# A change to a kernel

A Trainium2 kernel in raw Bass. Each change is traced through the code before it is run; then its result is given, and at the end why.

## The inputs

From the reference program:

~~~python
kernel_name = 'mk_flamingo_gated_d1_seqx_r8_9073a9'
~~~

The reference program's inputs, by name, type and shape:

~~~text
x: float32 [32, 64, 512]
ctx_4096: float32 [32, 64, 512]
g_xattn: float32 [1]
g_ffn: float32 [1]
L0_xattn_Wq: float32 [4096, 512]
L0_xattn_Wk: float32 [1024, 512]
L0_xattn_Wv: float32 [1024, 512]
L0_xattn_Wd: float32 [512, 4096]
L0_ffn_gate_w: float32 [1792, 512]
L0_ffn_gate_su: float32 [1792, 4]
L0_ffn_gate_sv: float32 [4, 512]
L0_ffn_up_w: float32 [1792, 512]
L0_ffn_up_su: float32 [1792, 4]
L0_ffn_up_sv: float32 [4, 512]
L0_ffn_down_w: float32 [512, 1792]
L0_ffn_down_su: float32 [512, 4]
L0_ffn_down_sv: float32 [4, 1792]
~~~

## The kernel

This version passes the check below. Parts that the changes do not touch are left out, as marked.

~~~python
from contextlib import ExitStack
import concourse.bass as bass
from concourse import mybir
F32 = mybir.dt.float32
F32R = mybir.dt.float32r
ALU = mybir.AluOpType
ACT = mybir.ActivationFunctionType
AX = mybir.AxisListType
P = 128
B, S, D = 32, 64, 512
T = B * S
TT = T // P
KC = D // P
HKV, G, DK = 8, 4, 128
C = 256
NCH = T // C
# ... lines 17 to 24 stand in the diff
R = 4
SCALE = float(DK) ** -0.5
MASKED = -3.0e38
EPS = 1e-5
NB = 2
BT = T // (2 * NB)
NHP = HKV * G // 2
NV, NK = NCH, HKV // 2
Q0 = NV + NK
NQ = Q0 + NB * NHP
NW = NQ - NV
# ... lines 36 to 39 left out
def flamingo(nc, es, x, ctx_t, g_xattn, g_ffn, w1, wq, wd, wf, sf_l, sf_r, out):
    base = 16512
    def at(kib, name, shape, dt=F32):
        return nc.alloc_sbuf_tensor_at(name, shape, dt, offset=base + int(kib * 1024))
    def sem(name):
        return es.enter_context(nc.semaphore(name))
    def f32(ap):
        return ap.bitcast(F32)
    def f32r(ap):
        return ap.bitcast(F32R)
    kd = nc.dram_tensor("k_scratch", [HKV, NCH, P, C], F32).ap()
    vd = nc.dram_tensor("v_scratch", [HKV, NCH, P, CT, DK], F32).ap()
# ... lines 52 to 59 stand in the diff
    bn = at(1.34375, "bn", [P, 2, 6])
    moments = at(1.40625, "moments", [P, 2, 2])
    veps = at(1.46875, "veps", [P, 2])
# ... lines 63 to 72 stand in the diff
    xb = at(11, "xb", [P, 8, 2, P])
    xc = [at(23, "xc0", [P, 4, 2, 7, 2, P], F32R), at(79, "xc1", [P, 4, 2, 7, 2, P], F32R)]
    wv_raw = at(23, "wv_raw", [P, 2 * KC, 512])
    c_hi = [at(39, "c_hi0", [P, KC, C], F32R), at(43, "c_hi1", [P, KC, C], F32R)]
    c_lo = [at(193, "c_lo0", [P, KC, C], F32R), at(197, "c_lo1", [P, KC, C], F32R)]
    c_first = at(47, "c_first", [P, KC, C])
    c_raw = [at(163, "c_raw0", [P, KC, C]), at(167, "c_raw1", [P, KC, C])]
# ... lines 80 to 107 left out
    q_sb = [at(3, "q_sb0", [P, 2, CB, 2, S]), at(7, "q_sb1", [P, 2, CB, 2, S])]
    X = at(23, "X", [P, TT, D])
    wd_raw = at(55, "wd_raw", [P, G, D])
    wd_hi = [at(63, "wd_hi0", [P, G, D], F32R), at(147, "wd_hi1", [P, G, D], F32R)]
# ... lines 112 to 119 stand in the diff
    xn2 = at(135, "xn2", [P, 2, D])
    xn2_cols = at(135, "xn2_cols", [P, 2, D], F32R)
# ... lines 122 to 132 left out
    d_hi = [at(kib, f"d_hi{n}", [P, 2, BT], F32R) for n, kib in enumerate((3, 168, 135))]
    d_lo = [at(kib, f"d_lo{n}", [P, 2, BT], F32R) for n, kib in enumerate((7, 73, 139))]
    f1 = at(11, "f1", [P, BT])
# ... lines 136 to 142 stand in the diff
    d_c = [sem(f"d_cb{n}") for n in range(2)]
# ... lines 144 to 155 left out
    g_const, g_pow, c_split, v_c0 = sem("g_const"), sem("g_pow"), sem("c_split"), sem("v_c0")
    v_c1 = sem("v_c1")
    g_t, g_s, g_wa, g_wd, g_xn = sem("g_t"), sem("g_s"), sem("g_wa"), sem("g_wd"), sem("g_xn")
# ... lines 159 to 163 left out
    p_st, p_o, p_y = sem("p_st"), sem("p_o"), sem("p_y")
    p_f = {n: sem(f"p_f{n}") for n in range(1, 8)}
    p_yf, p_xt2 = sem("p_yf"), sem("p_xt2")
    a_c0, a_chi, a_k, a_w1, a_tanh = sem("a_c0"), sem("a_chi"), sem("a_k"), sem("a_w1"), sem("a_tanh")
    a_xn2 = sem("a_xn2")
# ... lines 169 to 183 stand in the diff
    v_f1, v_f2, v_f21, v_f12, v_m, v_d, v_yf = (sem("v_f1"), sem("v_f2"), sem("v_f21"), sem("v_f12"), sem("v_m"),
                                                sem("v_d"), sem("v_yf"))
    LOADS = [0, 1, 2, 3, *range(1, NCH)]
    E_GAP = (NV - 1, NV)
    E_AT = {q: m for m, q in enumerate(q for q in range(NQ) if q not in E_GAP)}
    E_MOVE = E_AT[NV + 1]
    STATS = {q: m for m, q in enumerate((0, 3, 5, 7, 11, 15, 19, 23))}
# ... lines 191 to 220 left out
    def o_buffer(u):
        return 2 if u == 1 else u % 2
    def last_unit(m):
        return NU // 2 * (m // 4) + NU // 2 - 4 + m % 4
    NPAIR = NU // 2
# ... lines 226 to 233 left out
    def output_before(i):
# ... lines 235 to 247 stand in the diff
    COLUMNS1, SPLIT1 = ({p + n: m for p, m in ROWS1.items()} for n in range(1, 3))
    ROWS2 = {0: 4, 3: 5, 6: 6, 9: 7}
    COLUMNS2 = {2: 4, 5: 5, 8: 6, 12: 7}
    F_FIRST = NPAIR - 2
# ... lines 252 to 259 left out
    def _(sp):
# ... lines 261 to 334 left out
        def load_q_k(u):
            g, c = second(u)
            last = (c // 4) * NHP + 2 * g + 1
# ... lines 338 to 390 left out
        for q in range(NQ):
# ... lines 392 to 411 left out
            if q == Q0 + NHP + 8:
                sp.wait_ge(v_xlo, 8)
                for n in range(4):
                    sp.wait_ge(d_ko[n], 16 * NCH // 2)
# ... lines 416 to 431 left out
        for p in range(3, NPAIR):
            u = 2 * p
            load_v(u - 2)
            load_v(u - 1)
# ... lines 436 to 443 stand in the diff
                load_wd(p // 2 + 1)
            if p == NPAIR - 4:
                sp.wait_ge(d_eo, 16 * NP)
                for n in range(2):
                    sp.wait_ge(d_qo[n], 16 * NB * NHP // 2)
# ... lines 449 to 455 stand in the diff
            if n >= 2:
                load_down(n - 1)
            if n == NJ + 2:
                sp.wait_ge(v_yf, 8 * NJ)
                sp.dma_start(out[:TT // 2].rearrange("n p d -> p n d"), X[:, :TT // 2, :]).then_inc(d_out, 16)
        load_down(NF - 1)
        for k in range(8):
            sp.wait_ge(v_yf, 8 * (NF - 1) - 3 + k + 1)
            t = ffn_tile(NF - 1, k)
            sp.dma_start(out[t], X[:, t, :]).then_inc(d_out, 16)
        sp.wait_ge(d_out, 16 * 9)
    @block.tensor
    def _(pe):
        def three_pass(to, pairs, start=True, stop=True, onto=False):
            n = 0
            for (ah, al), (bh, bl) in pairs:
                for a, b in ((ah, bh), (ah, bl), (al, bh)):
                    last = pe.matmul(to, a, b, start=(start and n == 0), stop=(stop and n == 3 * len(pairs) - 1),
                                     skip_group_check=onto)
                    n += 1
            return last
        def keys(c):
# ... lines 478 to 481 left out
            for h in range(HKV):
# ... lines 483 to 489 left out
                if c == 0 and h == 0:
# ... lines 491 to 493 left out
                    last = three_pass(to, pairs[2:], start=False)
                else:
                    last = three_pass(to, pairs)
                if h % 2:
                    last.then_inc(p_k, 1)
        def columns(m):
            for p in range(2):
# ... lines 501 to 503 left out
                for k in range(KC):
                    last = pe.transpose(f32r(bank[4 + p][:, k * P:(k + 1) * P]), x_cols[:, p, k * P:(k + 1) * P],
# ... lines 506 to 516 left out
        def product(q, n, to, a, b, onto=False):
# ... lines 518 to 528 left out
        def quad(q):
            if q == 0:
                pe.wait_ge(v_wvl, 7)
                pe.wait_ge(a_k, 4 * NCH // 2 - 3)
# ... lines 533 to 537 left out
            else:
                pe.wait_ge(a_wa, 3 * (q - NV + 1))
                pe.wait_ge(g_wa, 3 * (q - NV + 1))
# ... lines 541 to 546 left out
            else:
                pe.wait_ge(a_k, 4 * NCH // 2 - 2)
            product(q, 6, 1, 4, 4)
            if q:
                pe.wait_ge(v_c12, q)
            else:
                pe.wait_ge(a_k, 4 * NCH // 2 - 1)
            product(q, 5, 2, 3, 3)
            if q in COLUMNS:
                columns(COLUMNS[q])
            if q:
                pe.wait_ge(v_c21, q)
            else:
                pe.wait_ge(a_k, 4 * NCH // 2)
# ... lines 561 to 568 stand in the diff
                effective(E_AT[q])
            pe.wait_ge(a_s5, q + 1)
            product(q, 3, 2, 6, 2, onto=True)
# ... lines 572 to 623 stand in the diff
                pe.wait_ge(v_t2, NQ)
            elif i == 1:
                pe.wait_ge(a_c11, NQ)
            elif i < 4:
                pe.wait_ge(v_y, i - 1)
            elif i < 2 * NU - 5 and i % 4 == 1:
                pe.wait_ge(v_turn, min((i + 7) // 2, NU - 2) + 1)
            elif i < 2 * NU - 5:
                pe.wait_ge(v_y, output_before(i) + 1)
            three_pass(bank[output_bank(i)][:, :],
                       [((o_hi[ob][:, e, t * P:(t + 1) * P], o_lo[o_buffer(u)][:, e, t * P:(t + 1) * P]),
                         (wd_hi[par][:, e, :], wd_lo[par][:, e, :])) for e in range(G)]).then_inc(p_y, 1)
        def columns2(m, banks):
            for p in range(2):
# ... lines 638 to 641 left out
                for k in range(KC):
                    last = pe.transpose(f32r(bank[banks[p]][:, k * P:(k + 1) * P]), xn2_cols[:, p, k * P:(k + 1) * P],
                                        ident_r[:, :])
                last.then_inc(p_xt2, 1)
        for q in range(NQ):
            if q == NQ - 3:
                scores(0)
                scores(1)
            if q == NQ - 1:
# ... lines 651 to 661 stand in the diff
            weighted_values(u - 4)
            weighted_values(u - 3)
            scores(u)
            scores(u + 1)
            output(2 * u - 9)
# ... lines 667 to 673 stand in the diff
        weighted_values(NU - 3)
        for i in range(2 * NU - 9, 2 * NU - 5):
            output(i)
        weighted_values(NU - 2)
        weighted_values(NU - 1)
        output(2 * NU - 5)
        def ffn_product(n, number, to, a, b, onto=False):
            blk = n // NJ
            lo = x2_lo_last[:, :, 0] if blk == 1 and b == 6 else x2_lo[blk][:, :, b]
# ... lines 683 to 718 left out
        def down(n):
# ... lines 720 to 724 left out
            for k in range(8):
                half, cols = k // 4, slice(k % 4 * P, (k % 4 + 1) * P)
# ... lines 727 to 755 left out
    def _(a):
# ... lines 757 to 799 left out
        def apply1(m):
            a.wait_ge(g_nm, m + 1)
            for p in range(2):
                a.activation(x_st[:, p, :], x_st[:, p, :], ACT.Identity, bias=shift[:, p:p + 1],
                             scale=rstd[:, p:p + 1]).then_inc(a_xn, 1)
# ... lines 805 to 813 left out
        def x_hi(m):
# ... lines 815 to 821 left out
            a.activation(xc[m // 4][:, m % 4, 0, :, :, :], xb[:, 1:8, :, :], ACT.Copy).then_inc(a_xhi, 1)
        def left_hi(w):
            p, raw, sums = w % 2, w_raw[w_buffer(w)], ws[w_buffer(w)]
            a.wait_ge(d_wq[p], 16 * (w // 2 + 1))
            if w == 0:
                a.wait_ge(g_cl, 3 * NCH)
# ... lines 828 to 831 left out
            a.activation(wa_hi[p][:, 0:2, :, :].rearrange("p n k d -> p (n k d)"), raw[:, 0, :],
                         ACT.Copy).then_inc(a_wa, 1)
            a.activation(wa_hi[p][:, 2, :, :].rearrange("p k d -> p (k d)"), raw[:, 1, D // 2:],
                         ACT.Copy).then_inc(a_wa, 1)
            a.wait_ge(g_s, 4 * (w + 1))
            a.activation(wa_hi[p][:, 3:7, :, :], sums[:, :, :, :], ACT.Copy).then_inc(a_wa, 1)
        def lr_hi(m):
# ... lines 839 to 841 left out
            a.activation(el[:, :], el_raw[m >= E_MOVE][:, :], ACT.Copy).then_inc(a_lr, 1)
            a.activation(er[:, :], er_raw[m >= E_MOVE][:, :], ACT.Copy).then_inc(a_lr, 1)
        def quad(q):
            w = q - NV
            if -1 <= w < NW - 1 and q < NQ - 1:
                left_hi(w + 1)
            a.wait_ge(p_p[1], q + 1)
# ... lines 849 to 866 stand in the diff
                x_columns(COLUMNS[q])
# ... lines 868 to 876 left out
            a.activation(result(q, 0, 0), split(q, bank[0][:, :]), ACT.Copy).then_inc(a_c11, 1)
            if q + 2 < NCH:
# ... lines 879 to 881 left out
            if q in APPLY:
# ... lines 883 to 889 stand in the diff
                if k >= 2:
                    a.wait_ge(p_y, 8 * (k - 1))
                if k == 1:
# ... lines 893 to 923 stand in the diff
                a.wait_ge(p_xt2, 2 * m)
            for p in range(2):
                a.activation(xn2[:, p, :], X[:, 2 * m + p, :], ACT.Identity, bias=shift[:, p:p + 1],
                             scale=rstd[:, p:p + 1]).then_inc(a_xn2, 1)
        def x2_columns(m, banks):
# ... lines 929 to 931 left out
            a.activation(xb2[:, 1:3, :, :], bank[banks[0]][:, :].rearrange("p (n k t) -> p n k t", n=2, k=2),
                         ACT.Copy).then_inc(a_xt2, 1)
            a.wait_ge(p_xt2, 2 * m + 2)
            a.activation(xb2[:, 0:4:3, :, :], bank[banks[1]][:, :].rearrange("p (n k t) -> p n k t", n=2, k=2),
                         ACT.Copy).then_inc(a_xt2, 1)
        def x2_hi_of(m):
# ... lines 938 to 946 left out
            a.activation(x2_hi[blk][:, s].rearrange("p n k t -> p (n k) t"),
                         xb2[:, 1:8, :, :].rearrange("p n k t -> p (n k) t"), ACT.Copy).then_inc(a_x2hi, 1)
# ... lines 949 to 977 left out
        def scaled(k):
# ... lines 979 to 987 left out
            a.activation((f1, ft1, ft2)[k - 5][:, :], bank[down_bank(n, k)][:, :], ACT.Copy,
                         scale=tg[:, 1:2]).then_inc(a_yf, 1)
# ... lines 990 to 1023 left out
        a.activation(c_hi[0][:, :2, :], c_first[:, :2, :], ACT.Copy).then_inc(a_c0, 1)
        for n in range(HKV):
            if n == 1:
                a.wait_ge(d_c1, 16)
                a.activation(c_hi[0][:, 2:, :], c_first[:, 2:, :], ACT.Copy).then_inc(a_chi, 1)
            a.wait_ge(d_w1[n // 2 + 1 if n else 0], 16)
            a.activation(wk_hi[:, n, :, :].rearrange("p k d -> p (k d)"), wk_raw[:, n, :], ACT.Copy).then_inc(a_w1, 1)
# ... lines 1031 to 1035 left out
        a.activation(tg[:, :], graw[:, :], ACT.Tanh).then_inc(a_tanh, 1)
# ... lines 1037 to 1041 left out
        for q in range(NQ):
            quad(q)
            if q in WD_FIRST:
# ... lines 1045 to 1059 stand in the diff
            if p in WD_EARLY:
                k, heads = WD_EARLY[p]
                for e in heads:
                    output_hi(k, e)
            if p in SPLIT1:
                x2_hi_of(SPLIT1[p])
# ... lines 1066 to 1081 stand in the diff
        for u in range(NU - 4, NU):
            out_hi(u)
# ... lines 1084 to 1086 left out
    def _(v):
        def c0_lo(half):
            part = slice(2 * half, 2 * half + 2)
            v.wait_ge(a_chi if half else a_c0, 1)
            v.tensor_tensor(c_lo[0][:, part, :], c_first[:, part, :], f32(c_hi[0][:, part, :]),
                            ALU.subtract).then_inc(v_c1 if half else v_c0, 1)
        def wv_sums():
# ... lines 1094 to 1098 left out
            v.tensor_tensor(wvs[:, 0], a21, a22, ALU.add).then_inc(v_ws, 1)
# ... lines 1100 to 1135 left out
        def effective(m):
# ... lines 1137 to 1140 left out
            v.tensor_tensor(e_eff[:, :], bank[7][:, :], e_raw[m >= E_MOVE][:, :], ALU.mult).then_inc(v_e, 1)
        def quad(q):
            w = q - NV
            if q:
                v.wait_ge(v_c12, q)
            v.wait_ge(p_p[6], q + 1)
            v.wait_ge(a_s1, q + 1)
            v.tensor_tensor(t1[:, :], bank[1][:, :], s1[:, :], ALU.add).then_inc(v_t1, 1)
# ... lines 1149 to 1153 left out
                ln_moments(APPLY[q])
            if q - 1 in X_SPLIT:
# ... lines 1156 to 1179 stand in the diff
                v.wait_ge(d_vo[V_BUFFER[q]], 16 * v_stored(q))
# ... lines 1181 to 1186 left out
            v.tensor_tensor(result(q, 1, 1), split(q, t2[:, :]), split(q, s5[:, :]), ALU.add).then_inc(v_c22, 1)
            v.wait_ge(p_p[4], q + 1)
            v.tensor_tensor(result(q, 1, 0), split(q, t2[:, :]), split(q, bank[3][:, :]),
                            ALU.subtract).then_inc(v_c21, 1)
            v.wait_ge(p_p[3], q + 1)
            v.tensor_tensor(result(q, 0, 1), split(q, bank[2][:, :]), split(q, t1[:, :]), ALU.add).then_inc(v_c12, 1)
            if q in E_AT and q < NQ - 2:
# ... lines 1194 to 1196 left out
            if q in STATS and q in X_SPLIT:
# ... lines 1198 to 1244 stand in the diff
            if i == 0:
                v.wait_ge(d_X, 32)
            if i == NU:
                v.wait_ge(d_X, 64)
            to = X[:, CT * second(u)[1] + t, :]
            v.scalar_tensor_tensor(to, bank[output_bank(i)][:, :], tg[:, 0:1], to, ALU.mult, ALU.add).then_inc(v_y, 1)
# ... lines 1251 to 1258 left out
        def x2_sums(m):
            n = 4 * (m - 4)
            v.wait_ge(a_xt2, 2 * m + 2)
# ... lines 1262 to 1267 left out
        def x2_lo_of(m, last=False):
# ... lines 1269 to 1282 left out
        def gated(n):
# ... lines 1284 to 1286 left out
            v.tensor_tensor(ft2[:, :], bank[1][:, :], f1[:, :], ALU.add).then_inc(v_f2, 1)
# ... lines 1288 to 1291 left out
            v.tensor_tensor(bank[0][:, :], bank[0][:, :], f1[:, :], ALU.mult).then_inc(v_m, 1)
# ... lines 1293 to 1295 left out
            v.tensor_tensor(bank[2][:, :], bank[2][:, :], ft1[:, :], ALU.add).then_inc(v_f12, 1)
        def d_lo_of(n, half):
            v.wait_ge(a_d, 2 * n + half + 1)
# ... lines 1299 to 1302 left out
        def gated_second(n):
            v.wait_ge(a_silu, 2 * n + 2)
            v.wait_ge(g_c22, n + 1)
            v.tensor_tensor(bank[2][:, :], bank[2][:, :], f5[:, :], ALU.mult).then_inc(v_m, 1)
        def add_ffn(n, tiles):
            for k in tiles:
# ... lines 1309 to 1311 left out
                to = X[:, ffn_tile(n, k), :]
                v.scalar_tensor_tensor(to, bank[down_bank(n, k)][:, :], tg[:, 1:2], to, ALU.mult, ALU.add).then_inc(v_yf, 1)
        v.wait_ge(g_const, 6)
# ... lines 1315 to 1321 stand in the diff
                c0_lo(1)
# ... lines 1323 to 1328 left out
        for q in range(NQ):
            if q == NQ - 3:
                turned(0)
                turned(1)
            if q == NQ - 1:
# ... lines 1334 to 1354 stand in the diff
            inverse(p - 1)
# ... lines 1356 to 1373 stand in the diff
                ln_moments(8 + ROWS1[p])
# ... lines 1375 to 1382 stand in the diff
            add_to_x(i)
        out_lo(NU - 2)
        out_lo(NU - 1)
        add_to_x(2 * NU - 5)
        for n in range(NF):
# ... lines 1388 to 1403 left out
            else:
# ... lines 1405 to 1407 left out
                for i in range(2 * NU - 4, 2 * NU):
                    add_to_x(i)
# ... lines 1410 to 1413 left out
        add_ffn(NF - 1, range(8))
# ... lines 1415 to 1428 stand in the diff
                g.wait_ge(p_k, 4 * (c - 1))
# ... lines 1430 to 1475 left out
        def left_sums(w):
            raw, sums = w_raw[w_buffer(w)], ws[w_buffer(w)]
# ... lines 1478 to 1487 left out
            g.tensor_tensor(to[0], a21, a22, ALU.add).then_inc(g_s, 1)
# ... lines 1489 to 1493 left out
        def left_lo(w):
            p, raw, sums = w % 2, w_raw[w_buffer(w)], ws[w_buffer(w)]
            raws = (raw[:, 0, :], raw[:, 1, D // 2:], sums[:, :, :, :].rearrange("p n k d -> p (n k d)"))
            for n, (part, raw) in enumerate(zip((slice(0, 2), slice(2, 3), slice(3, 7)), raws)):
                g.wait_ge(a_wa, 3 * w + n + 1)
                g.tensor_tensor(wa_lo[p][:, part, :, :].rearrange("p n k d -> p (n k d)"), raw,
                                f32(wa_hi[p][:, part, :, :]).rearrange("p n k d -> p (n k d)"),
                                ALU.subtract).then_inc(g_wa, 1)
        def output_lo(h, e):
# ... lines 1503 to 1525 stand in the diff
                g.wait_ge(p_xt2, 2 * m)
            for p in range(2):
                g.tensor_scalar(xn2[:, p, :], X[:, 2 * m + p, :], moments[:, p, 0:1], rstd[:, p:p + 1], ALU.subtract,
                                ALU.mult).then_inc(g_xn, 1)
        def x2_sums(m):
            g.wait_ge(a_xt2, 2 * m + 2)
# ... lines 1532 to 1537 left out
        def ffn_left_sums(n):
# ... lines 1539 to 1545 left out
            g.tensor_tensor(to[0], a21, a22, ALU.add).then_inc(g_fs, 1)
# ... lines 1547 to 1584 left out
        def add_scaled(k):
            to = X[:, ffn_tile(NF - 2, k), :]
            g.wait_ge(a_yf, k - 4)
            g.tensor_tensor(to, to, (f1, ft1, ft2)[k - 5][:, :], ALU.add).then_inc(g_yf, 1)
# ... lines 1589 to 1594 left out
        c_combinations_lo(1)
# ... lines 1596 to 1605 stand in the diff
                ln_pow(APPLY[q])
            if q + 2 < NCH:
                c_combinations_lo(q + 2)
            if 0 <= w + 1 < NW:
# ... lines 1610 to 1618 left out
            if q in WD_FIRST:
# ... lines 1620 to 1649 stand in the diff
                    output_lo(k, e)
            if p in COLUMNS1:
                x2_sums(COLUMNS1[p])
            if p in ROWS1:
                ln_pow(8 + ROWS1[p])
            if p == F_FIRST:
# ... lines 1656 to 1663 stand in the diff
            add_scaled(k)
def kernel(**inputs):
# ... lines 1666 to 1669 left out
    K4 = lambda w: w.reshape(KC, P, -1)
    wk = K4(a["L0_xattn_Wk"].T).reshape(KC, P, HKV, DK).transpose(2, 1, 0, 3).reshape(HKV, P, D)
# ... lines 1672 to 1678 stand in the diff
    su, sv = ({n: a[f"L0_ffn_{n}_{x}"] for n in ("gate", "up", "down")} for x in ("su", "sv"))
    left, right = np.zeros((NJ, 3, 4, 32, P), np.float32), np.zeros((NJ, 3, 4, 32, KC, P), np.float32)
    for n, name in enumerate(("gate", "up", "down")):
        for s in range(KC):
            rows = slice(R * s, R * s + R)
            at_j = (su if name != "down" else {"down": sv["down"].T})[name].T.reshape(R, NJ, P).transpose(1, 0, 2)
# ... lines 1685 to 1700 left out
~~~

## The check

Each version is built for the chip and then run in the instruction-level simulator with its race detector on. The run must end, and the outputs must be finite and agree with the reference within bounds. A version can fail by a data race, a semaphore race, a deadlock, NaN or inf, wrong values, a read of memory that it has not written, or a refusal by the build. The simulator fills memory that was never written with NaN and refuses most reads of bytes that still belong to an earlier tile.

## Change 1, to the kernel above

~~~diff
--- before.py
+++ after.py
@@ -17,8 +17,9 @@
 CB = C // S
 CT = C // P
 NU = HKV * NCH
-NR = 2 * CT * G
 HS = S // 2
+NR = 2 * G
+LR = S + HS
 I = 1792
 NJ = I // P
 NP = 3 * NJ
@@ -52,8 +53,8 @@
     qd = nc.dram_tensor("q_scratch", [HKV, NCH, P, 2, CB, 2, S], F32).ap()
     ed = nc.dram_tensor("ffn_eff_scratch", [NP, P, D], F32).ap()
     ident = at(0, "ident", [P, P])
-    mask3 = at(0.5, "mask3", [P, 3, S])
-    mask = at(1.75, "mask", [P, S])
+    mask4 = at(0.5, "mask4", [P, 4, HS])
+    mask = at(1.75, "mask", [P, HS])
     tg = at(1.25, "tg", [P, 2])
     graw = at(1.28125, "graw", [P, 2])
     neg_half = at(1.3125, "neg_half", [P, 2])
@@ -63,10 +64,8 @@
     neg_mean = at(1.4375, "neg_mean", [P, 2])
     rstd = at(1.5, "rstd", [P, 2])
     shift = at(1.625, "shift", [P, 2])
-    own_max, other_max, row_max, own_sum, other_sum, row_sum = (
-        at(0.5 + n / 8, name, [P, 2, NR]) for n, name in enumerate((
-            "own_max", "other_max", "row_max", "own_sum", "other_sum", "row_sum")))
-    row_inv = at(207.5, "row_inv", [P, 2, NR])
+    row_max, row_sum = (at(0.5 + n / 8, name, [P, NR, 2]) for n, name in enumerate(("row_max", "row_sum")))
+    row_inv = at(207.5, "row_inv", [P, NR, 2])
     x_st = at(3, "x_st", [P, 2, D])
     x_cols = at(3, "x_cols", [P, 2, D], F32R)
     ident_r = at(2.5, "ident_r", [P, P], F32R)
@@ -112,8 +111,8 @@
     wd_lo = [at(71, "wd_lo0", [P, G, D], F32R), at(155, "wd_lo1", [P, G, D], F32R)]
     k_sb = [at(11, "k_sb0", [P, C]), at(12, "k_sb1", [P, C])]
     v_sb = [at(13, "v_sb0", [P, CT, DK]), at(14, "v_sb1", [P, CT, DK])]
-    prob = [at(kib, f"prob{n}", [P, NR, HS]) for n, kib in enumerate((15, 203, 197, 199, 39, 41, 43))]
-    pt = [at(17, "pt0", [P, CT, G * S]), at(205, "pt1", [P, CT, G * S]), at(45, "pt2", [P, CT, G * S])]
+    prob = [at(kib, f"prob{n}", [P, NR, LR]) for n, kib in enumerate((15, 197, 39, 42))]
+    pt = [at(kib, f"pt{n}", [P, NR, LR]) for n, kib in enumerate((200, 203, 45, 48))]
     o_hi = [at(163, "o_hi0", [P, G, C], F32R), at(171, "o_hi1", [P, G, C], F32R)]
     o_lo = [at(167, "o_lo0", [P, G, C], F32R), at(19, "o_lo1", [P, G, C], F32R),
             at(135, "o_lo2", [P, G, C], F32R)]
@@ -136,7 +135,8 @@
     f5 = at(13, "f5", [P, BT])
     ft1 = at(15, "ft1", [P, BT])
     ft2 = at(17, "ft2", [P, BT])
-    bank = [es.enter_context(nc.psum_tensor(f"bank{i}", [P, 512], F32)) for i in range(8)]
+    banks = es.enter_context(nc.psum_tensor("bank", [P, 8, 512], F32))
+    bank = [banks[:, i, :] for i in range(8)]
     W1_PARTS = [(0, 1), (1, 2)] + [(n, n + 2) for n in range(2, HKV + 2 * KC, 2)]
     d_w1 = [sem(f"d_w1_{n}") for n in range(len(W1_PARTS))]
     d_c0, d_c1, d_g, d_x = sem("d_c0"), sem("d_c1"), sem("d_g"), sem("d_x")
@@ -169,15 +169,13 @@
     a_xt, a_xhi, a_wa, a_s1, a_s5, a_c11 = (sem("a_xt"), sem("a_xhi"), sem("a_wa"), sem("a_s1"), sem("a_s5"),
                                             sem("a_c11"))
     a_lr, a_wd, a_exp, a_o, a_xt2 = sem("a_lr"), sem("a_wd"), sem("a_exp"), sem("a_o"), sem("a_xt2")
-    a_mx, a_sx = sem("a_mx"), sem("a_sx")
     a_x2hi, a_fw, a_dn, a_f1, a_f5, a_silu, a_d = (sem("a_x2hi"), sem("a_fw"), sem("a_dn"), sem("a_f1"),
                                                    sem("a_f5"), sem("a_silu"), sem("a_d"))
     v_const, v_wk, v_ident = sem("v_const"), sem("v_wk"), sem("v_ident")
     v_bn, v_ln, v_eps, v_xn, v_xlo = sem("v_bn"), sem("v_ln"), sem("v_eps"), sem("v_xn"), sem("v_xlo")
     v_t1, v_t2, v_c22, v_c21, v_c12 = sem("v_t1"), sem("v_t2"), sem("v_c22"), sem("v_c21"), sem("v_c12")
     v_lr, v_e = sem("v_lr"), sem("v_e")
-    v_turn, v_max, v_mt, v_sum, v_tot, v_inv, v_pt = (sem("v_turn"), sem("v_max"), sem("v_mt"), sem("v_sum"),
-                                                    sem("v_tot"), sem("v_inv"), sem("v_pt"))
+    v_turn, v_max, v_sum, v_inv, v_pt = sem("v_turn"), sem("v_max"), sem("v_sum"), sem("v_inv"), sem("v_pt")
     g_mask, g_sub, g_p = sem("g_mask"), sem("g_sub"), sem("g_p")
     v_o, v_y, v_x2s, v_x2lo = sem("v_o"), sem("v_y"), sem("v_x2s"), sem("v_x2lo")
     a_yf, g_yf = sem("a_yf"), sem("g_yf")
@@ -235,13 +233,15 @@
         n = 3 * (i // 4) + (0, 0, 1, 2)[i % 4] - 2
         return 4 * (n // 3) + (0, 2, 3)[n % 3]
     def score_bank(u):
-        return 5 if u in (1, 3) else 6 + u % 2
-    def prob_of(u):
-        return prob[u % 4 if u >= 4 or u == 0 else 3 + u]
-    def pt_of(u):
-        return pt[2 if u == 1 else u % 2]
+        return 5 if u in (1, 3) else u - 2 if u in (4, 5) else 6 + u % 2
+    def prob_of(p):
+        return prob[p % 2 if p >= 2 else 2 + p]
+    def pt_of(p):
+        return pt[p % 2 if p >= 2 else 2 + p]
     def value_bank(u):
-        return 6 if u in (1, NU - 1) else 2 if u % 2 else 4
+        return 4 if u < 2 or u >= NU - 2 else 2
+    def value_columns(u):
+        return slice(u % 2 * G * S, (u % 2 + 1) * G * S)
     WD_LATE = {2 * k: (k, (0, 1)) for k in range(2, NWD)}
     WD_EARLY = {2 * k + 1: (k, (0, 1, 2, 3) if k == 1 else (2, 3)) for k in range(1, NWD)}
     ROWS1 = {18 + 3 * m: m for m in range(4)}
@@ -436,8 +436,8 @@
             for n in range(u + 2, min(u + 4, NU)):
                 load_q_k(n)
             if p == 4:
-                sp.wait_ge(v_pt, 4)
-                sp.wait_ge(p_o, 2)
+                sp.wait_ge(v_pt, 2)
+                sp.wait_ge(p_o, 4)
                 load_X(2)
                 load_X(3)
             if p % 2 == 1 and p // 2 + 1 < NWD:
@@ -449,7 +449,7 @@
                 load_f(0)
         load_v(NU - 2)
         load_v(NU - 1)
-        sp.wait_ge(v_pt, NU)
+        sp.wait_ge(v_pt, NPAIR)
         load_down(0)
         for n in range(1, NF):
             load_f(n)
@@ -561,8 +561,6 @@
             product(q, 4, 3, 2, 6)
             pe.wait_ge(a_s1, q + 1)
             product(q, 2, 0, 1, 1, onto=True)
-            if q == NQ - 1:
-                weighted_values(0)
             pe.wait_ge(v_t1, q + 1)
             product(q, 7, 1, 5, 5, onto=True)
             if q in E_AT:
@@ -572,52 +570,58 @@
         def scores(u):
             pe.wait_ge(d_q[u % 2], 16 * (u // 2 + 1))
             pe.wait_ge(d_k[u % 2], 16 * (u // 2 + 1))
-            if u >= 2:
-                pe.wait_ge(v_turn, u - 1)
             if u == 1:
                 pe.wait_ge(a_xt, 16)
-            if u in (4, 5):
-                pe.wait_ge(v_o, 4)
+            if u in (2, 3):
+                pe.wait_ge(v_turn, u - 1)
+            if u == 4:
+                pe.wait_ge(v_c12, NQ)
+            if u == 5:
+                pe.wait_ge(v_c21, NQ)
+            if u in (6, 7):
+                pe.wait_ge(v_o, 2)
+            if u >= 8:
+                pe.wait_ge(v_turn, u - 1)
             if u >= 8 and u % 2 == 0:
                 pe.wait_ge(v_y, 2 * u - 10)
-            for t in range(CT):
-                for b in range(2):
-                    cb = 2 * t + b
-                    last = pe.matmul(bank[score_bank(u)][b * S:(b + 1) * S, t * 256:(t + 1) * 256],
-                                     k_sb[u % 2][:, cb * S:(cb + 1) * S],
-                                     q_sb[u % 2][:, :, cb, :, :].rearrange("p a e s -> p a (e s)"),
-                                     start=True, stop=True)
+            columns = bank[score_bank(u)][:, :G * LR].rearrange("p (a e s) -> p a e s", a=2, e=2)
+            for half in range(2):
+                for b in range(CB):
+                    rows = slice(b * HS, (b + 1) * HS)
+                    last = pe.matmul(columns[rows, :, :, S:] if half else columns[rows, :, :, :S],
+                                     k_sb[u % 2][:, half * P + b * HS:half * P + (b + 1) * HS],
+                                     q_sb[u % 2][:, :, b, :, half * HS:], start=True, stop=True)
             last.then_inc(p_st, 1)
         def weighted_values(u):
-            pe.wait_ge(v_pt, u + 1)
+            pe.wait_ge(v_pt, u // 2 + 1)
             pe.wait_ge(d_v[u % 2], 16 * (u // 2 + 1))
             if u == 0:
                 pe.wait_ge(v_turn, 4)
-            elif u == 1:
-                pe.wait_ge(v_turn, 3)
                 pe.wait_ge(v_e, NP)
-            elif u == 3:
-                pe.wait_ge(v_c12, NQ)
-                pe.wait_ge(v_c21, NQ)
-            elif u == NU - 1:
+            elif u == 2:
+                pe.wait_ge(v_turn, 6)
+            if u >= 2:
+                pe.wait_ge(v_o, u - 1)
+            if u == NU - 2:
                 pe.wait_ge(v_turn, NU)
                 pe.wait_ge(v_y, 2 * NU - 6)
-            else:
-                pe.wait_ge(v_o, 2 * u - 2)
-            if u % 2 and (u + 1) // 2 in COLUMNS1:
-                pe.wait_ge(a_xt2, 2 * COLUMNS1[(u + 1) // 2] + 2)
-            for t in range(CT):
-                for b in range(2):
-                    rows = slice(b * S, (b + 1) * S)
-                    last = pe.matmul(bank[value_bank(u) + b][:, t * 256:(t + 1) * 256], v_sb[u % 2][rows, t, :],
-                                     pt_of(u)[rows, t, :], start=True, stop=True)
+            if u % 2 == 0 and u // 2 + 1 in COLUMNS1:
+                pe.wait_ge(a_xt2, 2 * COLUMNS1[u // 2 + 1] + 2)
+            turned = pt_of(u // 2)[:, u % 2 * G:(u % 2 + 1) * G, :]
+            for half in range(2):
+                for b in range(CB):
+                    rows = slice(b * HS, (b + 1) * HS)
+                    to = bank[value_bank(u) + b][:, value_columns(u)].rearrange("p (e s) -> p e s", e=G)
+                    last = pe.matmul(to[:, :, half * HS:], v_sb[u % 2][rows, half, :],
+                                     turned[rows, :, S:] if half else turned[rows, :, :S],
+                                     start=not half, stop=bool(half), skip_group_check=True)
             last.then_inc(p_o, 1)
         def output(i):
             u, t = i // 2, i % 2
             par, ob = (u // 4) % 2, u % 2
             if t == 0:
-                pe.wait_ge(a_o, 2 * u + 2)
-                pe.wait_ge(v_o, 2 * u + 2)
+                pe.wait_ge(a_o, u + 1)
+                pe.wait_ge(v_o, NU if u == NU - 2 else u + 1)
                 pe.wait_ge(g_wd, 4 * (u // 4) + 4)
                 pe.wait_ge(a_wd, 4 * (u // 4) + 4)
             if i == 0:
@@ -651,11 +655,12 @@
                 scores(2)
                 scores(3)
             quad(q)
+        weighted_values(0)
         weighted_values(1)
+        scores(4)
+        scores(5)
         output(0)
         output(1)
-        scores(4)
-        scores(5)
         output(2)
         for p in range(3, NPAIR):
             u = 2 * p
@@ -667,7 +672,7 @@
             output(2 * u - 8)
             output(2 * u - 7)
             if p in COLUMNS1:
-                pe.wait_ge(v_o, 2 * u - 4)
+                pe.wait_ge(v_o, u - 2)
                 columns2(COLUMNS1[p], (2, 3))
             output(2 * u - 6)
         weighted_values(NU - 4)
@@ -849,18 +854,12 @@
             if q:
                 a.wait_ge(v_t2, q)
             a.activation(s1[:, :], bank[0][:, :], ACT.Copy).then_inc(a_s1, 1)
-            if q == NQ - 1:
-                other_sums(0)
             if q == 0:
                 lr_hi(0)
             a.wait_ge(p_p[5], q + 1)
             if q:
                 a.wait_ge(v_c22, q)
             a.activation(s5[:, :], bank[2][:, :], ACT.Copy).then_inc(a_s5, 1)
-            if q == NQ - 2:
-                other_maxima(0)
-            if q == NQ - 1:
-                other_maxima(1)
             if q in X_SPLIT:
                 x_hi(X_SPLIT[q])
             if q in COLUMNS:
@@ -883,7 +882,6 @@
                 apply1(APPLY[q])
             if q == NQ - 2:
                 exponentials(0)
-                exponentials(1)
         def output_hi(k, e):
             if e == 0:
                 a.wait_ge(d_wd, 16 * (k + 1))
@@ -893,31 +891,16 @@
                     a.wait_ge(p_p[3], NQ)
                     a.wait_ge(v_e, NP)
             a.activation(wd_hi[k % 2][:, e, :], wd_raw[:, e, :], ACT.Copy).then_inc(a_wd, 1)
-        def other_maxima(p):
-            a.wait_ge(v_max, 2 * p + 2)
-            if p:
-                a.wait_ge(v_mt, p)
-            for n in range(4):
-                a.activation(other_max[(n ^ 1) * HS:(n ^ 1) * HS + HS, :, :], own_max[n * HS:n * HS + HS, :, :],
-                             ACT.Copy).then_inc(a_mx, 1)
-        def other_sums(p):
-            a.wait_ge(v_sum, 2 * p + 2)
-            if p:
-                a.wait_ge(v_tot, p)
-            for n in range(4):
-                a.activation(other_sum[(n ^ 1) * HS:(n ^ 1) * HS + HS, :, :], own_sum[n * HS:n * HS + HS, :, :],
-                             ACT.Copy).then_inc(a_sx, 1)
-        def exponentials(u):
-            a.wait_ge(g_sub, u + 1)
-            a.activation(prob_of(u)[:, :, :], prob_of(u)[:, :, :], ACT.Exp, scale=SCALE).then_inc(a_exp, 1)
+        def exponentials(p):
+            a.wait_ge(g_sub, 2 * p + 2)
+            a.activation(prob_of(p)[:, :, :], prob_of(p)[:, :, :], ACT.Exp, scale=SCALE).then_inc(a_exp, 1)
         def out_hi(u):
             a.wait_ge(p_o, u + 1)
             if u >= 2:
                 a.wait_ge(p_y, 2 * u - 2)
-            for b in range(2):
-                a.activation(o_hi[u % 2][:, :, :].rearrange("p e (t b s) -> p b t e s", t=CT, b=2)[:, b],
-                             bank[value_bank(u) + b][:, :].rearrange("p (t e s) -> p t e s", t=CT, e=G),
-                             ACT.Copy).then_inc(a_o, 1)
+            a.activation(o_hi[u % 2][:, :, :].rearrange("p e (b s) -> p b e s", b=CB),
+                         banks[:, value_bank(u):value_bank(u) + CB, value_columns(u)].rearrange(
+                             "p b (e s) -> p b e s", e=G), ACT.Copy).then_inc(a_o, 1)
         def apply2(m):
             a.wait_ge(g_nm, 8 + m + 1)
             if m:
@@ -1045,15 +1028,10 @@
                 if q == WD_FIRST[0]:
                     a.wait_ge(p_p[3], Q0 + NHP)
                 output_hi(0, q - WD_FIRST[0])
+        exponentials(1)
         out_hi(0)
+        out_hi(1)
         exponentials(2)
-        exponentials(3)
-        out_hi(1)
-        other_sums(1)
-        other_maxima(2)
-        exponentials(4)
-        exponentials(5)
-        other_sums(2)
         for p in range(3, NPAIR):
             u = 2 * p
             out_hi(u - 4)
@@ -1066,16 +1044,13 @@
             out_hi(u - 3)
             if p in COLUMNS1:
                 apply2(COLUMNS1[p])
-            other_maxima(p)
             if p in WD_LATE:
                 k, heads = WD_LATE[p]
                 for e in heads:
                     output_hi(k, e)
-            exponentials(u)
-            exponentials(u + 1)
+            exponentials(p)
             if p in COLUMNS1:
                 x2_columns(COLUMNS1[p], (2, 3))
-            other_sums(p)
             if p == F_FIRST:
                 for part in range(3):
                     gate_up_hi(0, part)
@@ -1156,24 +1131,16 @@
                 x_lo(X_SPLIT[q - 1])
             if q == NQ - 2:
                 maxima(0)
-                maxima(1)
-                row_maxima(0)
             if q == NQ - 1:
                 inverse(0)
-                maxima(2)
+                maxima(1)
                 probs_turned(0)
-                maxima(3)
-                probs_turned(1)
-                row_maxima(1)
             v.wait_ge(p_p[7], q + 1)
             if q:
                 v.wait_ge(v_c21, q)
             v.tensor_tensor(t2[:, :], bank[1][:, :], s1[:, :], ALU.add).then_inc(v_t2, 1)
             if q >= NQ - 2:
                 effective(E_AT[q])
-            if q == NQ - 1:
-                v.wait_ge(a_tanh, 1)
-                out_lo(0)
             v.wait_ge(v_t2, q + 1)
             v.wait_ge(a_s5, q + 1)
             if 2 <= q < NV:
@@ -1198,47 +1165,42 @@
                 stats1(STATS[q])
             if q == NQ - 2:
                 sums(0)
-                sums(1)
         def turned(u):
             v.wait_ge(p_st, u + 1)
-            if u == 5:
-                v.wait_ge(g_wa, 3 * NW)
-            v.transpose(prob_of(u)[:, :, :].rearrange("p n k -> p (n k)"), bank[score_bank(u)][:, :]).then_inc(v_turn, 1)
-        def maxima(u):
-            v.wait_ge(g_mask, u + 1)
-            v.tensor_reduce(own_max[:, u % 2, :], prob_of(u)[:, :, :], AX.X, ALU.max).then_inc(v_max, 1)
-        def row_maxima(p):
-            v.wait_ge(a_mx, 4 * (p + 1))
+            v.transpose(prob_of(u // 2)[:, u % 2 * G:(u % 2 + 1) * G, :].rearrange("p n k -> p (n k)"),
+                        bank[score_bank(u)][:, :G * LR]).then_inc(v_turn, 1)
+        def maxima(p):
+            v.wait_ge(g_mask, p + 1)
             if p:
                 v.wait_ge(g_sub, 2 * p)
-            v.tensor_tensor(row_max[:, :, :], own_max[:, :, :], other_max[:, :, :], ALU.max).then_inc(v_mt, 1)
-        def sums(u):
-            v.wait_ge(a_exp, u + 1)
-            v.tensor_reduce(own_sum[:, u % 2, :], prob_of(u)[:, :, :], AX.X, ALU.add).then_inc(v_sum, 1)
+            for n, keys in enumerate((slice(0, HS), slice(HS, LR))):
+                v.tensor_reduce(row_max[:, :, n], prob_of(p)[:, :, keys], AX.X, ALU.max).then_inc(v_max, 1)
+        def sums(p):
+            v.wait_ge(a_exp, p + 1)
+            for n, keys in enumerate((slice(0, HS), slice(HS, LR))):
+                v.tensor_reduce(row_sum[:, :, n], prob_of(p)[:, :, keys], AX.X, ALU.add).then_inc(v_sum, 1)
         def inverse(p):
-            v.wait_ge(a_sx, 4 * (p + 1))
-            v.tensor_tensor(row_sum[:, :, :], own_sum[:, :, :], other_sum[:, :, :], ALU.add).then_inc(v_tot, 1)
-            v.wait_ge(v_tot, p + 1)
+            v.wait_ge(v_sum, 2 * p + 2)
             if p:
                 v.wait_ge(g_p, 2 * p)
             v.reciprocal(row_inv[:, :, :], row_sum[:, :, :]).then_inc(v_inv, 1)
-        def probs_turned(u):
-            v.wait_ge(g_p, u + 1)
-            if u >= 2:
-                v.wait_ge(p_o, u - 1)
-            v.transpose(pt_of(u)[:, :, :].rearrange("p t k -> p (t k)"),
-                        prob_of(u)[:, :, :].rearrange("p n k -> p (n k)")).then_inc(v_pt, 1)
+        def probs_turned(p):
+            v.wait_ge(g_p, 2 * p + 2)
+            if p == 2:
+                v.wait_ge(g_wa, 3 * NW)
+            if p >= 4:
+                v.wait_ge(p_o, 2 * p - 2)
+            v.transpose(pt_of(p)[:, :, :].rearrange("p n k -> p (n k)"),
+                        prob_of(p)[:, :, :].rearrange("p n k -> p (n k)")).then_inc(v_pt, 1)
         def out_lo(u):
             if u >= 2:
                 v.wait_ge(p_y, 2 * u - 2)
             if u == 3:
                 v.wait_ge(d_eo, 16 * NP)
-            for b in range(2):
-                v.wait_ge(a_o, 2 * u + b + 1)
-                lo, hi = (o[:, :, :].rearrange("p e (t b s) -> p b t e s", t=CT, b=2)[:, b]
-                          for o in (o_lo[o_buffer(u)], o_hi[u % 2]))
-                v.tensor_tensor(lo, bank[value_bank(u) + b][:, :].rearrange("p (t e s) -> p t e s", t=CT, e=G), f32(hi),
-                                ALU.subtract).then_inc(v_o, 1)
+            v.wait_ge(a_o, u + 1)
+            lo, hi = (o[:, :, :].rearrange("p e (b s) -> p b e s", b=CB) for o in (o_lo[o_buffer(u)], o_hi[u % 2]))
+            v.tensor_tensor(lo, banks[:, value_bank(u):value_bank(u) + CB, value_columns(u)].rearrange(
+                "p b (e s) -> p b e s", e=G), f32(hi), ALU.subtract).then_inc(v_o, 1)
         def add_to_x(i):
             u, t = i // 2, i % 2
             v.wait_ge(p_y, i + 1)
@@ -1315,7 +1277,7 @@
         v.tensor_copy(ident_r[:, :], ident[:, :]).then_inc(v_ident, 1)
         for n in range(4):
             rows = slice(n * HS, (n + 1) * HS)
-            v.tensor_copy(mask[rows, :], mask3[rows, n // 2 + n % 2, :]).then_inc(v_const, 1)
+            v.tensor_copy(mask[rows, :], mask4[rows, n, :]).then_inc(v_const, 1)
         c0_lo(0)
         for n in range(HKV):
             if n == 1:
@@ -1334,21 +1296,18 @@
                 turned(2)
                 turned(3)
             quad(q)
+        v.wait_ge(a_tanh, 1)
+        out_lo(0)
+        sums(1)
+        inverse(1)
         out_lo(1)
-        sums(2)
-        sums(3)
-        inverse(1)
-        add_to_x(0)
         turned(4)
         turned(5)
-        probs_turned(2)
-        probs_turned(3)
-        maxima(4)
-        maxima(5)
+        probs_turned(1)
+        add_to_x(0)
+        maxima(2)
         add_to_x(1)
-        row_maxima(2)
-        sums(4)
-        sums(5)
+        sums(2)
         for p in range(3, NPAIR):
             u = 2 * p
             add_to_x(2 * u - 10)
@@ -1356,18 +1315,14 @@
             out_lo(u - 4)
             turned(u)
             turned(u + 1)
-            probs_turned(u - 2)
-            probs_turned(u - 1)
+            probs_turned(p - 1)
             add_to_x(2 * u - 9)
-            maxima(u)
-            maxima(u + 1)
+            maxima(p)
             out_lo(u - 3)
             add_to_x(2 * u - 8)
-            row_maxima(p)
             if p in SPLIT1:
                 x2_lo_of(SPLIT1[p])
-            sums(u)
-            sums(u + 1)
+            sums(p)
             add_to_x(2 * u - 7)
             if p in ROWS1:
                 stats2(ROWS1[p])
@@ -1375,8 +1330,7 @@
         add_to_x(2 * NU - 10)
         inverse(NPAIR - 1)
         out_lo(NU - 4)
-        probs_turned(NU - 2)
-        probs_turned(NU - 1)
+        probs_turned(NPAIR - 1)
         add_to_x(2 * NU - 9)
         out_lo(NU - 3)
         for i in range(2 * NU - 8, 2 * NU - 5):
@@ -1415,14 +1369,13 @@
     @block.gpsimd
     def _(g):
         g.memset(ident[:, :], 0.0).then_inc(g_const, 1)
-        g.memset(mask3[:, :, :], 0.0).then_inc(g_const, 1)
+        g.memset(mask4[:, :, :], 0.0).then_inc(g_const, 1)
         g.memset(neg_half[:, :], -0.5).then_inc(g_const, 1)
         g.wait_ge(g_const, 3)
         g.affine_select(out=ident[:, :], in_=ident[:, :], compare_op=ALU.not_equal, fill=1.0, base=0,
                         pattern=[[-1, P]], channel_multiplier=1).then_inc(g_const, 1)
-        whole = mask3[:, :, :].rearrange("p c (n k) -> p c n k", n=2)
-        g.affine_select(out=whole, in_=whole, compare_op=ALU.is_ge, fill=MASKED, base=0,
-                        pattern=[[-S, 3], [HS, 2], [-1, HS]], channel_multiplier=1).then_inc(g_const, 2)
+        g.affine_select(out=mask4[:, :, :], in_=mask4[:, :, :], compare_op=ALU.is_ge, fill=MASKED, base=0,
+                        pattern=[[-HS, 4], [-1, HS]], channel_multiplier=1).then_inc(g_const, 2)
         def c_lo_of(c):
             g.wait_ge(a_chi, c + 1)
             if c >= 2:
@@ -1503,23 +1456,25 @@
             g.wait_ge(a_wd, 4 * h + e + 1)
             g.tensor_tensor(wd_lo[h % 2][:, e, :], wd_raw[:, e, :], f32(wd_hi[h % 2][:, e, :]),
                             ALU.subtract).then_inc(g_wd, 1)
-        def masked(u):
-            if u == 0:
+        def masked(p):
+            if p == 0:
                 g.wait_ge(v_const, 4)
-            g.wait_ge(v_turn, u + 1)
-            to = prob_of(u)[:, :, :].rearrange("p (n t) k -> p n (t k)", t=2)
-            g.tensor_tensor(to, to, mask[:, :].rearrange("p (o k) -> p o k", o=1).broadcast_to([P, NR // 2, S]),
+            g.wait_ge(v_turn, 2 * p + 2)
+            to = prob_of(p)[:, :, :].rearrange("p n (j k) -> p n j k", j=3)[:, :, 0:3:2, :]
+            g.tensor_tensor(to, to, mask[:, :].rearrange("p (o j k) -> p o j k", o=1, j=1).broadcast_to([P, NR, 2, HS]),
                             ALU.add).then_inc(g_mask, 1)
-        def less_max(u):
-            g.wait_ge(v_mt, u // 2 + 1)
-            to = prob_of(u)[:, :, :]
-            g.tensor_tensor(to, to, row_max[:, u % 2, :].rearrange("p (n o) -> p n o", o=1).broadcast_to([P, NR, HS]),
-                            ALU.subtract).then_inc(g_sub, 1)
-        def over_sum(u):
-            g.wait_ge(v_inv, u // 2 + 1)
-            to = prob_of(u)[:, :, :]
-            g.tensor_tensor(to, to, row_inv[:, u % 2, :].rearrange("p (n o) -> p n o", o=1).broadcast_to([P, NR, HS]),
-                            ALU.mult).then_inc(g_p, 1)
+        def less_max(p):
+            g.wait_ge(v_max, 2 * p + 2)
+            for n, keys in enumerate((slice(0, HS), slice(HS, LR))):
+                to = prob_of(p)[:, :, keys]
+                g.tensor_tensor(to, to, row_max[:, :, n:n + 1].broadcast_to([P, NR, keys.stop - keys.start]),
+                                ALU.subtract).then_inc(g_sub, 1)
+        def over_sum(p):
+            g.wait_ge(v_inv, p + 1)
+            for n, keys in enumerate((slice(0, HS), slice(HS, LR))):
+                to = prob_of(p)[:, :, keys]
+                g.tensor_tensor(to, to, row_inv[:, :, n:n + 1].broadcast_to([P, NR, keys.stop - keys.start]),
+                                ALU.mult).then_inc(g_p, 1)
         def apply2(m):
             g.wait_ge(g_pow, 8 + m + 1)
             if m:
@@ -1596,10 +1551,8 @@
         for q in range(NQ):
             w = q - NV
             if q == NQ - 1:
-                masked(2)
-                masked(3)
+                masked(1)
                 over_sum(0)
-                over_sum(1)
             if q + 2 < NCH:
                 c_sums(q + 2)
             if q < NV and q in APPLY:
@@ -1620,30 +1573,21 @@
                 output_lo(0, q - WD_FIRST[0])
             if q == NQ - 3:
                 masked(0)
-                masked(1)
             if q == NQ - 2:
                 less_max(0)
-                less_max(1)
+        less_max(1)
+        over_sum(1)
+        masked(2)
         less_max(2)
-        less_max(3)
-        over_sum(2)
-        over_sum(3)
-        masked(4)
-        masked(5)
-        less_max(4)
-        less_max(5)
         for p in range(3, NPAIR):
             u = 2 * p
-            over_sum(u - 2)
-            over_sum(u - 1)
-            masked(u)
-            masked(u + 1)
+            over_sum(p - 1)
+            masked(p)
             if p in WD_EARLY:
                 k, heads = WD_EARLY[p]
                 for e in heads:
                     output_lo(k, e)
-            less_max(u)
-            less_max(u + 1)
+            less_max(p)
             if p in WD_LATE:
                 k, heads = WD_LATE[p]
                 for e in heads:
@@ -1656,8 +1600,7 @@
                 ffn_left_sums(0)
                 for part in range(3):
                     ffn_left_lo(0, part)
-        over_sum(NU - 2)
-        over_sum(NU - 1)
+        over_sum(NPAIR - 1)
         for n in range(NF):
             ffn(n)
         for k in range(5, 8):
@@ -1672,7 +1615,7 @@
     wv = K4(a["L0_xattn_Wv"].T).reshape(KC, P, 2, 512).transpose(2, 0, 1, 3).reshape(2 * KC, P, 512)
     wq = K4(a["L0_xattn_Wq"].T).reshape(KC, P, HKV, G, DK).transpose(2, 1, 3, 0, 4).reshape(HKV, P, G * D)
     wd = a["L0_xattn_Wd"].T.reshape(HKV, G, DK, D).transpose(0, 2, 1, 3).reshape(HKV, P, G * D)
-    ctx = a["ctx_4096"].reshape(NCH, C, KC, P).transpose(0, 3, 2, 1)
+    ctx = a["ctx_4096"].reshape(NCH, CB, 2, HS, KC, P).transpose(0, 5, 4, 2, 1, 3).reshape(NCH, P, KC, C)
     up = [K4(a[f"L0_ffn_{n}_w"].T).reshape(KC, P, NJ, P).transpose(2, 1, 0, 3).reshape(NJ, P, D) for n in ("gate", "up")]
     down = a["L0_ffn_down_w"].T.reshape(NJ, P, D)
     wf = np.stack([*up, down], 1).reshape(NP, P, D)
~~~

### Trace

1. Inventory of the diff.
- Constants: NR 16→8, LR=96.
- `mask4` [P,4,32], `mask` [P,32]; `row_max`, `row_sum`, `row_inv` become [P,8,2]. The `own_*`/`other_*` tiles go.
- `prob` ×4 (15, 197, 39, 42) and `pt` ×4 (200, 203, 45, 48), 3 KiB each.
- PSUM becomes one tensor `banks`, with `bank[i]` as views.
- `a_mx`, `a_sx`, `v_mt`, `v_tot` go.
- `score_bank`, `prob_of`, `pt_of`, `value_bank` change; `value_columns` is new.
- sp: waits before `load_X(2)` and `load_down(0)`.
- pe: `scores`, `weighted_values`, `output` waits, call order.
- a: `exponentials` per pair; `out_hi` is one copy over four banks.
- v: `turned`, `maxima`, `sums`, `inverse`, `probs_turned`, `out_lo`, call order.
- g: mask build, `masked`, `less_max`, `over_sum`.
- Host: `ctx` is permuted to (half, batch, 32).

2. Mask. `g_const` gets 1+1+1+1+2=6, matching `v.wait_ge(g_const, 6)`. The select keeps 0 where p-32c-k>=0. Rows n copy column block n, so q'>=k is kept in each quadrant. `mask4` ends at 1.0 KiB, below `tg` at 1.25. `row_max` reuses its bytes only after `g_mask`, which follows `v_const` 4. The values are right.

3. Scores layout. Key columns `half*P + b*HS` match the host order (half, b, 32). Half 0 takes 64 queries into s 0:64; half 1 takes queries 32..63 into s 64:96. Each quadrant b gets 4×96=384 columns, all written. After the 32×32 transposes, 0:32 is low queries × low keys and 32:96 is high queries × 64 keys. The two reductions match these, and `0:3:2` masks exactly the diagonal blocks. Turning back gives `turned[rows, :, :S]` for low keys and `S:` for high keys; `v_sb[rows, half, :]` holds the same tokens.

4. Accumulation bits. In `weighted_values`, half 0 has `start=True` on 64 queries and half 1 adds onto queries 32..63 with `start=False`. Each b has its own bank, so nothing clears its bits between the two. Unit u+1 later starts in other columns of those banks. The Trainium skill (PSUM) states that `first_mm` clears bits, not data, so unit u's finished sums survive. Within a unit, row tiles 0/32/64/96 write four different banks, so its row tiles never share one.

5. Operand forms. `out_hi` and `out_lo` read [P,4,4,64] with one PSUM input; three free dimensions fit. `masked` on GpSimd touches SBUF only. Transposes are 384 and 768 wide, both multiples of 32. Nothing is refused on the printed rules.

6. SBUF placement. Pairs 0 and 1 sit at 39-45 with `pt` at 45-51, inside `X` tiles 8..13. `load_X(2)` waits `v_pt` 2 and `p_o` 4: both `prob` tiles have been turned and units 0..3 have read both `pt` tiles. That closes it. `prob[1]` at 197-200 is written by `turned(6)`, before the moved `g_wa` wait. Could GpSimd still be in `wa_lo` or its sums? `turned(6)` waits `p_st` 7, and PE passed `g_wa` 3*NW in quad NQ-1 first, so it is ordered. The new bytes 201-203 have unseen earlier tenants; the wait stands before `probs_turned(2)`.

7. Statistics reuse. `maxima(p)` waits `g_sub` 2p. `sums(p)` overwrites `row_sum`: had `inverse(p-1)` finished? `a_exp` p+1 follows `less_max(p)`, which GpSimd issues after `over_sum(p-1)`, which waited `v_inv` p. `row_inv` waits `g_p` 2p. All three close.

8. Deadlock. In the last quad v runs `inverse(0)` (sums(0) done), `maxima(1)` (`masked(1)` is first on g), then `probs_turned(0)` (`over_sum(0)` next on g). Afterwards PE does `weighted_values(0)` and `(1)`; ACT does `exponentials(1)`, whose `less_max(1)` has its `v_max` 4, then `out_hi(0)`; v does `out_lo(0)`, `sums(1)`, `inverse(1)`. `scores(6)` wants `v_o` 2, which precedes `turned(4)`. At p=3, `weighted_values(2)` has `v_pt` 2 and `v_turn` 6. At the end, `weighted_values(62)` wants `v_y` 122, supplied by output 121. No cycle appears.

9. PSUM ownership. Units 0 and 1 use banks 4..7; units 2..61 use 2..5; 62 and 63 use 4..7. `scores(4)` and `(5)` take banks 2 and 3 after `v_c12`/`v_c21` NQ, and `weighted_values(2)` waits `v_turn` 6. `scores(6)` in bank 6 waits `v_o` 2. Bytes are ordered here.

10. Does unit u+1 write a bank while unit u is drained? Unit 0 writes columns 0:256 of banks 4..7, then `then_inc(p_o, 1)`. `out_hi(0)` waits only `p_o` 1 and reads banks 4..7. `weighted_values(1)` comes next on PE with `v_pt` 1 and `d_v` only, and writes columns 256:512 of those same banks in all quadrants. No increment by `out_hi(0)` is awaited, and `out_hi(0)` does not await `p_o` 2.

11. Middle trip, p=10 (u=20): `weighted_values(16)` then `(17)`; the latter waits `v_o` 16, meaning units 0..15. `out_hi(16)` waits `p_o` 17 and reads banks 2..5 while unit 17 may be written there. `out_lo(16)` on v and `out_hi(17)` on ACT also read the same banks: `out_hi(17)` waits `p_o` 18 and `p_y` 32, neither of which follows `out_lo(16)`. The even case closes: `output(34)` waits `v_o` 18 before `weighted_values(18)`. The last pair, 62 and 63, repeats the opening in banks 4..7.

12. Weight of that. The Trainium skill (PSUM) states that two engines in one bank × quadrant collide even at disjoint columns, reads against reads included, and that the guard must be by bank. The earlier code alternated banks 4,5 and 2,3 and waited `v_o` 2u-2, so neighbouring units were separate; this change puts them together. The bytes are disjoint, so a detector working only on bytes would stay silent. Actual overlap also depends on timing.

13. Forecast. Arithmetic, mask, waits and space trace clean. The standing fault is the unordered bank sharing of units u and u+1, met first between `weighted_values(1)` and `out_hi(0)`. A data race by PSUM bank conflict is the likeliest failure; a pass remains quite possible if only bytes are compared.

Verdict before the run: it fails with a data race (chance of passing: 50 in 100).

### Result

The version failed with a data race.

~~~text
PsumBankConflict: PSUM bank conflict (core 0): Activation READ(bank) and the earlier PE WRITE(bank) both use PSUM bank 4, partitions 0-31, and nothing orders them: the earlier instruction is PE instruction #2383 and engine Activation is only synchronized with PE instructions through #2378.
Prior Instruction I-4516 :  PE Matmult out=[dt.float32@bank_set+2336:[[4096, 128], [64, 4], [1, 32]]] in=[dt.float32@pt2_136_set+448:[[768, 32], [96, 4], [1, 32]], dt.float32@v_sb1_129_set+128:[[256, 32], [1, 128]]] start_tensor_calc=False stop_tensor_calc=True tile_size=(32, 128) tile_position=(0, 0) 
Current Instruction I-11414 : ACT Activation wait:S[p_o]>=1 out=[dt.float32r@o_hi0_138_set:[[1024, 128], [64, 4], [256, 4], [1, 64]]] in=[dt.float32@bank_set+2048:[[4096, 128], [512, 4], [1, 256]], 0, 1, 0] func=ActivationFunctionType.Copy  update:S[a_o]++1
~~~

## Trying a fix

Step 10 found it: the ACT read of bank 4 is `out_hi(0)`, known to follow PE only through #2378, while PE #2383 is a `start=False` matmul of `weighted_values(1)` in columns 256:512. Step 11 names the later pairs. Each unit must await the previous unit's drain.

~~~diff
--- before.py
+++ after.py
@@ -601,6 +601,6 @@
             elif u == 2:
                 pe.wait_ge(v_turn, 6)
-            if u >= 2:
-                pe.wait_ge(v_o, u - 1)
+            if u:
+                pe.wait_ge(v_o, u)
             if u == NU - 2:
                 pe.wait_ge(v_turn, NU)
~~~

`v_o` u means `out_lo(u - 1)` has ended, and it follows `out_hi(u - 1)` through `a_o`. So PE writes the banks only after both readers, and `out_hi(u)` follows through `p_o`. The risk is a deadlock: `out_lo(0)` stands before `turned(4)`, and `out_lo(62)` needs only `p_y` 122, which earlier outputs supply. A hidden fault in left-out bank or space assignments remains possible; a pass is likelier. Chance of passing: 77 in 100.

The patched version passed the check.

The run confirms that the pair is ordered and nothing deadlocks; the patched version was not run on a chip. The patch cures the fault and keeps the packed columns, giving up the overlap of an odd unit's matmuls with the previous unit's drain. The added wait matters only for odd units: even units from 2 on were already ordered by `output`. "needs only `p_y` 122" omits `a_o` 63. Step 11's odd-unit pairs are covered, but were not tested alone.

## Why change 1 failed

The deciding rule comes from the check's report, which goes by bank and partitions, and from the Trainium skill's PSUM page: two engines in one bank × quadrant collide even at disjoint columns. Before the change, neighbouring units had separate banks. A chip would be exposed too: per that page, overlap raises `PSUM_COLLISION` and colliding reads mostly return wrong data. Whether they overlap in time was not run.

The trace in hindsight. Steps 10 and 11 decided it and hold. Step 12 simplified: the earlier units 1 and 63 used banks 6 and 7, not 2 and 3, and units 0, 1, 3 and 63 did not take the `v_o` 2u-2 wait.

The result settles the doubt in steps 12 and 13: the detector works by bank, not only by bytes. Step 11's second fault, `out_lo(16)` against `out_hi(17)`, is closed in the patched version: `weighted_values(17)` awaits `v_o` 17, and `out_hi(17)` follows that unit through `p_o` 18. Step 6 touched unseen earlier tenants; the patched version leaves that placement as it was and passed.

To carry over. When a change packs two units' matmul outputs into different columns of the same PSUM banks, check, for each bank and quadrant that both units use, that every two accesses by different engines among PE, ACT and Vector are ordered, reads against reads included.
